# A change to a kernel

A Trainium2 kernel in Tile. Each change is traced through the code before it is run; then its result is given, and at the end why.

## The inputs

From the reference program:

~~~python
kernel_name = 'mk_decoder_postln_d1_seqx_r2_418d53'
~~~

The reference program's inputs, by name, type and shape:

~~~text
x: float32 [4, 1024, 512]
ctx_1024: float32 [4, 64, 512]
L0_attn_norm1_w: float32 [512]
L0_attn_norm2_w: float32 [512]
L0_attn_in_proj_w: float32 [2048, 512]
L0_attn_conv_w: float32 [1024, 1, 4]
L0_attn_conv_b: float32 [1024]
L0_attn_x_proj_w: float32 [64, 1024]
L0_attn_dt_proj_w: float32 [1024, 32]
L0_attn_dt_proj_b: float32 [1024]
L0_attn_A_log: float32 [1024, 16]
L0_attn_D: float32 [1024]
L0_attn_out_proj_w: float32 [512, 1024]
L0_attn_w1: float32 [2048, 512]
L0_attn_w2: float32 [2048, 512]
L0_attn_w3: float32 [512, 2048]
L0_xattn_Wq: float32 [512, 512]
L0_xattn_bq: float32 [512]
L0_xattn_Wk: float32 [512, 512]
L0_xattn_bk: float32 [512]
L0_xattn_Wv: float32 [512, 512]
L0_xattn_bv: float32 [512]
L0_xattn_Wo: float32 [512, 512]
L0_xattn_bo: float32 [512]
L0_xattn_w1: float32 [64, 3]
L0_xattn_b1: float32 [64]
L0_xattn_w2: float32 [64, 64]
L0_xattn_b2: float32 [64]
L0_xattn_w3: float32 [1, 64]
L0_xattn_b3: float32 [1]
L0_ffn_W: float32 [512, 512]
L0_ffn_b: float32 [512]
L0_ffn_R: float32 [8, 512]
L0_ffn_A: float32 [8, 16, 512]
L0_ffn_B: float32 [8, 512, 16]
~~~

## The kernel

This version passes the check below. Parts that the changes do not touch are left out, as marked.

~~~python
import math
from contextlib import ExitStack
import numpy as np
import concourse.bass as bass
import concourse.tile as tile
from concourse import mybir
from concourse.masks import make_identity
F32 = mybir.dt.float32
F32R = mybir.dt.float32r
I32 = mybir.dt.int32
AF = mybir.ActivationFunctionType
ALU = mybir.AluOpType
# ... lines 13 to 35 left out
    "th": (1, 0),
    "tl": (1, 0),
    "wh": (1, 2),
    "wl": (1, 3),
    "b": [(2, 2), (2, 2), (3, 2), (3, 2), (6, 2), (6, 3), (7, 2), (7, 3)],
    "d1": (1, 1),
    "d2": (1, 3),
    "d3": (2, 1),
    "d4": (2, 2),
    "d5": [(3, 0), (3, 1)],
    "d6": [(3, 2), (4, 2)],
    "nm": [(1, 0), (1, 1), (2, 1), (2, 1)],
    "nr": (2, 2),
    "nx": [(5, 0), (5, 0), (5, 1), (5, 1)],
    "t": [(5, 1), (6, 1), (7, 1), (7, 3)],
}
CP = {
    "S0": {
        "load": -6, "keys": 5.5, "turn": [0, 0.3], "turn_hi": [0.6, 0.9], "turn_lo": [0.7, 1.0],
        "query": [2, 3, 4, 5], "query_add": [2.6, 3.6, 4.6, 5.6], "query_hi": [2.7, 3.7, 4.7, 5.7],
        "query_lo": [2.8, 3.8, 4.8, 5.8], "score": [8, 9, 10, 11],
        "less_max": [8.6, 9.6, 10.6, 11.6], "exps": [9.1, 10.1, 11.1, 12.1],
        "sum": [9.5, 10.5, 11.5, 12.5], "square": [9.8, 10.8, 11.8, 12.8],
        "sum2": [10.2, 11.2, 12.2, 13.2],
    },
    "E0": {
        "totals": 13.4, "features": 13.8, "features_copy": 14.0, "hidden1": 14.2, "gelu1": 14.4,
        "hidden2": 14.8, "gelu2": 15.0, "hidden3": 15.3, "clip": 15.5, "invert": 15.7,
    },
    "S": {
        "load": 6.8063, "keys": 13.2591, "turn": [11.7268, 13.579], "turn_hi": [13.3906, 13.8672],
        "turn_lo": [14.0622, 14.1685], "query": [14.885, 15.9939, 16.7565, 17.0963],
        "query_add": [15.3845, 16.3112, 17.5378, 18.8758],
        "query_hi": [15.4284, 16.7679, 17.8624, 19.4106],
        "query_lo": [15.7642, 17.2924, 21.0613, 19.4657],
        "score": [19.2696, 19.556, 21.2694, 23.1372],
        "less_max": [19.9832, 21.7357, 23.7924, 25.1397],
        "exps": [22.0141, 24.0528, 24.6468, 26.0563], "sum": [22.3978, 24.612, 25.7066, 26.5579],
        "square": [23.9057, 25.0461, 26.2896, 26.5673], "sum2": [24.2256, 25.9739, 26.677, 27.0318],
    },
    "E": {
        "totals": 27.3869, "features": 28.0937, "features_copy": 28.1834, "hidden1": 29.2515,
        "gelu1": 29.3064, "hidden2": 29.5237, "gelu2": 29.6579, "hidden3": 29.9955, "clip": 30.0201,
        "invert": 30.1705,
    },
    "A": {
        "load": 4.8073, "add_bo": [8.0175, 12.0199], "turn_d": [0.0, 0.3522, 1.5891, 2.5962],
        "exps": [1.3946, 1.9853, 3.1101, 3.472], "exps_hi": [1.669, 2.573, 3.4271, 5.2048],
        "exps_lo": [2.2436, 3.2868, 3.8313, 5.6916], "products": [2.8256, 4.7221, 4.8703, 6.5875],
        "numerators": [6.918, 8.1017], "invert": 7.3055, "invert_hi": 7.498, "invert_lo": 7.7828,
        "spread": [7.9918, 8.0174], "divide": [8.2038, 8.3973], "heads_hi": [8.7996, 9.4637],
        "heads_lo": [9.4194, 9.5751], "project": [11.0471, 11.4318],
        "project_add": [11.9255, 12.6361], "moments": [12.2801, 12.8953], "norm_r": 13.9379,
        "norm_x": [15.3091, 15.6071], "turn": [15.9897, 16.0545], "turn_hi": [16.6463, 16.7919],
        "turn_lo": [17.1958, 17.3038], "add_fb": [16.6538, 18.8527],
        "dense": [17.5047, 17.7125, 18.1517, 18.9751], "dense_low": [17.8862, 20.3368],
        "dense_add": [17.9063, 20.5641], "route1": 20.7324, "route2": 20.9151, "route3": 21.5002,
        "route4": 22.338, "turn_g": 22.7185, "split_g": 23.9458, "lora": [25.8335, 25.8436],
        "lora_add": [25.8719, 26.843], "moments2": [27.7427, 28.6662], "norm_r2": 29.8869,
        "norm_x2": [31.4522, 32.0695],
    },
    "V": -1.8160467800000006,
}
EARLY = ('load', 'keys', 'turn', 'turn_hi', 'turn_lo', 'query', 'query_add', 'query_hi', 'query_lo')
LATE = ('score', 'less_max', 'exps', 'sum', 'square', 'sum2')
DE = (1, 1, 1, 2, 3)
NP = {
    "h": (2, 2),
    "s": (3, 3),
    "r": (4, 0),
    "a": (4, 2),
    "x": [(6, 1), (6, 1), (7, 1), (7, 1)],
    "t": 8,
    "u": (1, 2),
    "l": (1, 3),
    "g": [(1, 2), (2, 3), (1, 3), (2, 3), (3, 3)],
    "f": (2, 2),
    "m": (3, 2),
    "q": (4, 3),
    "z": [(9, 3), (9, 3), (10, 3), (10, 3)],
# ... lines 116 to 121 stand in the diff
H, DK, SK = 16, 32, 64
E, R = 8, 16
ER = E * R
V_N1, V_N2, V_CW, V_CB, V_DTB, V_D, V_BQ, V_BK = 0, 4, 8, 40, 48, 56, 64, 68
V_ALL = 72
def f32(t):
    return t.bitcast(F32)
def split(nc, hi, lo, x, eng=None):
    nc.scalar.copy(hi, x)
    (eng or nc.vector).tensor_tensor(lo, x, f32(hi), ALU.subtract)
def mm3(nc, ps, s, m, start, stop, **kw):
    nc.tensor.matmul(ps, s[0], m[0], start=start, stop=False, **kw)
    nc.tensor.matmul(ps, s[0], m[1], start=False, stop=False, **kw)
    nc.tensor.matmul(ps, s[1], m[0], start=False, stop=stop, **kw)
def rsqrt(nc, pool, out, v, tag):
    shape = list(out.shape)
    r = pool.tile(shape, F32, tag=tag + "r", name="rs_r")
    w = pool.tile(shape, F32, tag=tag + "w", name="rs_w")
    nc.scalar.activation(r, v, AF.Ln)
    nc.scalar.activation(r, r, AF.Exp, scale=-0.5)
    nc.vector.tensor_tensor(w, v, r, ALU.mult)
    nc.vector.tensor_tensor(w, w, r, ALU.mult)
    nc.vector.tensor_scalar(w, w, -0.5, 1.5, ALU.mult, ALU.add)
    nc.vector.tensor_tensor(out, r, w, ALU.mult)
def rsqrt_v(nc, pool, out, v, tag):
    shape = list(out.shape)
    r = pool.tile(shape, F32, tag=tag + "r", name="rs_r")
    w = pool.tile(shape, F32, tag=tag + "w", name="rs_w")
    nc.vector.tensor_scalar(w.bitcast(I32), v.bitcast(I32), 1, None, ALU.logical_shift_right)
    nc.vector.tensor_scalar(
        r.bitcast(I32), w.bitcast(I32), -1.0, float(0x5F3759DF), ALU.mult, ALU.add
    )
    nc.vector.tensor_scalar(v, v, -0.5, None, ALU.mult)
    for i in range(3):
        nc.vector.tensor_tensor(w, r, r, ALU.mult)
        nc.vector.tensor_tensor(w, w, v, ALU.mult)
        nc.vector.scalar_tensor_tensor(out if i == 2 else r, w, 1.5, r, ALU.add, ALU.mult)
def rsqrt_p(nc, pool, out, v, tag):
    shape = list(out.shape)
    r = pool.tile(shape, F32, tag=tag + "r", name="rs_r")
    w = pool.tile(shape, F32, tag=tag + "w", name="rs_w")
    nc.gpsimd.tensor_scalar(
        r.bitcast(I32), v.bitcast(I32), -0.5, float(0x5F3759DF), ALU.mult, ALU.add
    )
    for i in range(3):
        nc.gpsimd.tensor_tensor(w, r, r, ALU.mult)
        nc.gpsimd.tensor_tensor(w, w, v, ALU.mult)
        nc.gpsimd.tensor_scalar(w, w, -0.5, 1.5, ALU.mult, ALU.add)
        nc.gpsimd.tensor_tensor(out if i == 2 else r, r, w, ALU.mult)
def moment(nc, pool, mv, x, tag):
    six = pool.tile([P, 6], F32, tag=tag + "six", name="six")
    nc.vector.bn_stats(six, x)
    nc.vector.bn_aggr(mv, six)
def moments(nc, pool, x, tag):
    n = x.shape[1]
    mv = pool.tile([P, n, 2], F32, tag=tag + "mv", name="mv")
    for t in range(n):
        moment(nc, pool, mv[:, t], x[:, t], tag)
    return mv
def rms_scale(nc, pool, mv, tag, rsqrt=rsqrt):
    n = mv.shape[1]
    v = pool.tile([P, n], F32, tag=tag + "v", name="rms_v")
    nc.vector.tensor_tensor(v, mv[:, :, 0], mv[:, :, 0], ALU.mult)
    nc.vector.scalar_tensor_tensor(v, v, 1e-5, mv[:, :, 1], ALU.add, ALU.add)
    r = pool.tile([P, n], F32, tag=tag + "rs", name="rms_r")
    rsqrt(nc, pool, r, v, tag)
    return r
def layer_norm(nc, pool, x, tag, rsqrt=rsqrt):
    mv = moments(nc, pool, x, tag)
    n = x.shape[1]
    v = pool.tile([P, n], F32, tag=tag + "v", name="ln_v")
    nc.vector.tensor_scalar(v, mv[:, :, 1], 1e-5, None, ALU.add)
    r = pool.tile([P, n], F32, tag=tag + "rs", name="ln_r")
    rsqrt(nc, pool, r, v, tag)
    for t in range(n):
        nc.vector.tensor_scalar(
            x[:, t], x[:, t], mv[:, t, 0:1], r[:, t : t + 1], ALU.subtract, ALU.mult
        )
def tokens(d, c, t=T):
    return d[c * t : (c + 1) * t].rearrange("(t p) d -> p t d", p=P)
def steps(units):
    for u in units:
        u()
        yield
def weave(*streams):
    streams = list(streams)
    while streams:
        for s in list(streams):
            if next(s, streams) is streams:
# ... lines 211 to 241 left out
class Slots:
    def __init__(self):
        self.now, self.due = 0, {}
    def at(self, d, phase, f, *args):
        self.due.setdefault((self.now + d, phase), []).append(lambda: f(*args))
    def run(self, phase):
        for f in self.due.pop((self.now, phase), ()):
            f()
def in_proj(nc, pp, w, at, xn):
    ps = pp.tile([P, T], F32, tag="mm", name="ps_in")
# ... lines 252 to 260 left out
def mamba_in(tc, cn, a, dr, sx):
# ... lines 262 to 264 left out
    slots = Slots()
    at, run = slots.at, slots.run
    with ExitStack() as ctx:
# ... lines 268 to 343 left out
                ps = pp.tile([P, T], F32, tag="mm", name="ps_t")
# ... lines 345 to 426 left out
                ps = pp.tile([P, NT, P], F32, tag="mm", name="ps_c")
# ... lines 428 to 484 left out
        def slot(c, j):
            run(0)
            if c < NC:
                now[0].conv(j)
            run(1)
            if c < NC:
                now[0].gate(j)
            run(2)
            if c < NC:
                if j == 0 and c + 1 < NC:
                    n = now[1] = Step(c + 1)
# ... lines 496 to 503 left out
                if j == KI - 1:
                    now.pop(0)
                    now.append(None)
            run(3)
            slots.now += 1
        nc = tc.nc
        now = [Step(0), None]
        for t in range(NT):
            now[0].moments(t)
        now[0].scale()
        for t in range(NT):
            now[0].normed(t)
        for k in range(KD):
            now[0].turn(k)
            for d in range(2):
                for i in range(4):
                    run(i)
                slots.now += 1
# ... lines 522 to 534 left out
        while n < 9:
            slot(NC, n)
            n += 1
    def rest():
        n = 9
        while slots.due:
            slot(NC, n)
            n += 1
            yield
    return rest()
def scan_mlp(tc, cn, a, dr, before, bx, then):
# ... lines 546 to 549 left out
    with ExitStack() as ctx, ExitStack() as sx:
# ... lines 551 to 560 left out
        class Step:
# ... lines 562 to 578 left out
                )
            def times_b(self, jp):
                if jp == 0:
                    self.hs = dp.tile([P, GJ, T], F32, tag="hs", name="hs")
                nc.gpsimd.tensor_tensor(
                    self.hs[:, 2 * jp : 2 * jp + 2], pks[self.g, jp, 1],
                    bs[self.k].to_broadcast([P, 2, T]), ALU.mult,
                )
            def exp(self, i):
                j = GJ * self.half + i
                self.da[i] = pd.tile([P, T], F32, tag="da", name="da")
                nc.scalar.activation(
                    self.da[i], pks[self.g, i // 2, 0][:, i % 2], AF.Exp,
                    scale=cn["aneg"][:, j, self.n : self.n + 1],
                )
            def scan(self, i):
                h = self.hs[:, i]
                nc.vector.tensor_tensor_scan(
                    h, self.da.pop(i), h, 0.0, ALU.mult, ALU.add
                )
            def first_decay(self):
                js = slice(GJ * self.half, GJ * self.half + GJ)
                m = firsts[self.g] = cp.tile([P, GJ, NS], F32, tag="first", name="first", bufs=2)
                dt0 = cn["dt0"][:, self.c // 2, js].unsqueeze(2).to_broadcast([P, GJ, NS])
                nc.gpsimd.tensor_tensor(m, cn["aneg"][:, js], dt0, ALU.mult)
                nc.scalar.activation(m, m, AF.Exp)
            def first_carry(self):
                m = firsts[self.g]
                js = slice(GJ * self.half, GJ * self.half + GJ)
                nc.gpsimd.tensor_tensor(m, m, carry[:, js], ALU.mult)
            def carry_in(self, jp):
                m = firsts[self.g]
                for i in range(2 * jp, 2 * jp + 2):
                    h = self.hs[:, i, 0:1]
                    nc.scalar.activation(
                        h, h, AF.Identity, bias=m[:, i, self.n : self.n + 1]
                    )
            def carry(self):
                if self.first:
                    j = GJ * self.half
                    nc.scalar.copy(carry[:, j : j + GJ, self.n], self.hs[:, :, T - 1])
            def turn(self, t):
                self.ps = ph.tile([P, GJ, P], F32, tag="h", name="ps_h")
                for i in range(GJ):
                    nc.tensor.transpose(self.ps[:, i], self.hs[:, i, t * P : (t + 1) * P], ident)
            def times_c(self, t):
                c = cts[self.c][:, t, self.n : self.n + 1]
                ps = self.ps.rearrange("p i d -> p (i d)")
                if self.n == 0:
                    acc = accs[self.g, t] = ap.tile([P, GJ * P], F32, tag="acc", name="acc")
                    nc.scalar.activation(acc, ps, AF.Copy, scale=c)
                elif (self.n, t) in AS or self.n in JS:
                    acc = accs[self.g, t]
                    hc = yp.tile([P, GJ * P], F32, tag="hc", name="hc", bufs=6)
                    nc.scalar.activation(hc, ps, AF.Copy, scale=c)
                    if self.n not in JS:
                        at(1, 3, nc.gpsimd.tensor_tensor, acc, acc, hc, ALU.add)
                    else:
                        hcs.setdefault((self.g, t), []).append(hc)
                else:
                    acc = accs[self.g, t]
                    nc.vector.scalar_tensor_tensor(acc, ps, c, acc, ALU.mult, ALU.add)
            def load_uz(self, i, eng):
                jp, jj = divmod(GJ * self.half + i, 2)
                uz = uzs[self.g, i] = yp.tile([P, 2, T], F32, tag="uz", name="uz")
                eng.dma_start(uz, dr["pk"][self.c][jp][:, jj, 2:4])
            def end(self):
                for i in range(GJ):
                    y = []
                    for e, f in zip(
                        NP["e"],
                        (self.turn_back, self.add_u, self.times_z),
                    ):
                        at(e[0] + 3 * i, e[1], f, i, y)
            def turn_back(self, i, y):
                ps = ph.tile([P, NT, P], F32, tag="h", name="ps_y")
                for t in range(NT):
                    parts = [accs[self.g, t], *hcs[self.g, t]]
                    for x in parts:
                        nc.tensor.matmul(
# ... lines 659 to 664 stand in the diff
                nc.vector.scalar_tensor_tensor(
                    y[1], uzs[self.g, i][:, 0], cn["dhalf"][:, GJ * self.half + i :][:, 0:1], y[0],
                    ALU.mult, ALU.add,
                )
            def times_z(self, i, y):
                nc.gpsimd.tensor_tensor(y[1], y[1], uzs.pop((self.g, i))[:, 1], ALU.mult)
                jp, jj = divmod(GJ * self.half + i, 2)
                at(1, 3, nc.scalar.dma_start, dr["y"][self.c][jp][:, jj], y[1])
                if i < 2:
                    at(1, 3, self.load_uz, i + 2, nc.scalar)
        def at(d, phase, f, *args):
            due.setdefault((now[0] + d, phase), []).append(lambda: f(*args))
        def run(phase):
            for f in due.pop((now[0], phase), ()):
                f()
        class Mlp:
            def __init__(self, c):
                self.c = c
                self.h = xp.tile([P, NT, D], F32, tag="h", name="h", bufs=2)
                nc.sync.dma_start(self.h, tokens(a["x"], c))
                self.ws, self.ps, self.gs = {}, {}, {}
            def out_proj(self):
                self.ss = sm.tile([P, NT], F32, tag="ss", name="ss")
                self.r = sm.tile([P, NT], F32, tag="nr", name="nr")
                hn = [gp.tile([P, 2, T], F32R, tag="gs", name="hn", bufs=6) for i in range(2)]
                self.hn = [f32(hn[t // 2][:, t % 2]) for t in range(NT)]
                ys, ws = [], []
                for jp in range(KI // 2):
                    ys.append(f32(wp.tile([P, 2, T], F32R, tag="w12", name="wy")))
                    nc.sync.dma_start(ys[jp], dr["y"][self.c][jp])
                    ws.append(f32(wp.tile([P, 2, D], F32R, tag="w3", name="wo", bufs=6)))
                    nc.sync.dma_start(ws[jp], a["w_out"][:, 2 * jp : 2 * jp + 2])
                for t in range(NT):
                    ps = pp.tile([P, D], F32, tag="mm", name="ps_o")
                    for j in range(KI):
                        jp, jj = divmod(j, 2)
                        nc.tensor.matmul(
                            ps, ys[jp][:, jj, t * P : (t + 1) * P], ws[jp][:, jj],
                            start=j == 0, stop=j == KI - 1,
                        )
                        if j == KI - 1:
                            at(*NP["h"], self.norm_h, t, ps)
                            at(*NP["s"], self.norm_sq, t)
                            at(*NP["a"], self.norm_add, t)
                            if t == NT - 1:
                                at(*NP["r"], self.norm_r)
# ... lines 711 to 717 stand in the diff
                )
            def norm_sq(self, t):
                sq = gp.tile([P, D], F32, tag="g", name="sq")
                nc.scalar.activation(sq, self.hn[t], AF.Square, accum_out=self.ss[:, t : t + 1])
            def norm_r(self):
                nc.gpsimd.tensor_scalar(
                    self.ss, self.ss, 1.0 / D, 1e-5, ALU.mult, ALU.add
                )
                rsqrt_p(nc, sm, self.r, self.ss, "n")
            def norm_x(self, t):
                nc.scalar.activation(
                    self.hn[t], self.hn[t], AF.Copy, scale=self.r[:, t : t + 1]
                )
            def norm_add(self, t):
                nc.gpsimd.tensor_tensor(self.h[:, t], self.h[:, t], self.hn[t], ALU.add)
            def turns(self):
# ... lines 734 to 740 stand in the diff
                        xp.tile([P, KD, T], F32R, tag=f"xn{i}", name=f"xn{i}") for i in range(2)
                    ]
                ps = pp.tile([P, T], F32, tag="mm", name="ps_t")
                for t in range(NT):
                    nc.tensor.transpose(
                        ps[:, t * P : (t + 1) * P],
                        self.hn[t][:, k * P : (k + 1) * P], ident,
                    )
                at(*NP["u"], self.turn_hi, k, ps)
                at(*NP["l"], self.turn_lo, k, ps)
            def turn_hi(self, k, ps):
                w = cn["pvec"][:, V_N2 + k : V_N2 + k + 1]
                nc.scalar.activation(self.xn[0][:, k], ps, AF.Copy, scale=w)
            def turn_lo(self, k, ps):
                w = cn["pvec"][:, V_N2 + k : V_N2 + k + 1]
                nc.vector.scalar_tensor_tensor(
                    self.xn[1][:, k], ps, w, f32(self.xn[0][:, k]), ALU.mult, ALU.subtract
                )
            def product(self, f, i):
                if i == 0:
                    w3 = wp.tile([P, 2, D], F32R, tag="w3", name="w3", bufs=6)
                    nc.sync.dma_start(f32(w3), dr["w3"][f])
                    self.ws[f] = w3
                    self.gs[f] = (
                        gp.tile([P, T], F32, tag="g", name="g"),
                        gp.tile([P, 2, T], F32R, tag="gs", name="gs", bufs=6),
                    )
                w = wp.tile([P, 2, KD, P], F32R, tag="w12", name="w12")
                nc.sync.dma_start(
                    f32(w), dr["w12"][f // 4][:, i, :, :, f % 4 * P : (f % 4 + 1) * P]
                )
                self.ps[f, i] = pp.tile([P, T], F32, tag="mm", name="ps_ab")
                for k in range(KD):
                    mm3(
                        nc, self.ps[f, i], (w[:, 0, k], w[:, 1, k]),
# ... lines 776 to 785 stand in the diff
                    nc.scalar.activation(g, self.ps[f, 0], AF.Tanh, scale=0.5)
                elif i == 1:
                    nc.vector.scalar_tensor_tensor(
                        g, g, 1.0, self.ps[f, 0], ALU.add, ALU.mult
                    )
                elif i == 2:
                    nc.vector.tensor_tensor(g, g, self.ps[f, 1], ALU.mult)
                elif i == 3:
                    nc.scalar.copy(s[:, 0], g)
                else:
                    nc.gpsimd.tensor_tensor(s[:, 1], g, f32(s[:, 0]), ALU.subtract)
            def out(self, q):
                fs = range(q * FG, (q + 1) * FG)
                if q == KF // FG - 1:
                    self.end()
                for t in range(NT):
                    s = slice(t * P, (t + 1) * P)
                    ps = pp.tile([P, D], F32, tag="mm", name="ps_m")
                    for f in fs:
                        g, w3 = self.gs[f][1], self.ws[f]
                        mm3(
                            nc, ps, (g[:, 0, s], g[:, 1, s]), (w3[:, 0], w3[:, 1]),
                            f == fs[0], f == fs[-1],
                        )
                        if f == fs[-1]:
                            at(*NP["f"], self.sum_x, t, ps)
                            if q == KF // FG - 1:
                                at(*NP["m"], self.end_moment, t)
                                if t == NT - 1:
# ... lines 815 to 821 stand in the diff
                    if f == at_f and start:
                        other = start()
                        yield from until(GJ * 2 * NS * (other.c + 1) + 18)
                    for i in range(2):
                        yield from self.product(f, i)
                        if other and f == at_f and i == 0:
                            yield from other.out_proj()
                    if f % FG == 0 and f:
                        yield from self.out(f // FG - 1)
                if other:
                    yield from other.turns()
                else:
                    yield from until(now[0] + 4)
                yield from self.out(KF // FG - 1)
                return other
            def sum_x(self, t, ps):
                nc.vector.scalar_tensor_tensor(
                    self.h[:, t], ps, 0.5, self.h[:, t], ALU.mult, ALU.add
                )
            def end(self):
                self.mv = sm.tile([P, NT, 2], F32, tag="nmv", name="mv")
                self.r = sm.tile([P, NT], F32, tag="nrs", name="ln_r")
                self.nb = sm.tile([P, NT], F32, tag="nb", name="nb")
            def end_moment(self, t):
                moment(nc, sm, self.mv[:, t], self.h[:, t], "n")
            def end_r(self):
                eng, rsqrt = (nc.vector, rsqrt_v) if self.c == NC - 1 else (nc.gpsimd, rsqrt_p)
                v = sm.tile([P, NT], F32, tag="nv", name="ln_v")
                eng.tensor_scalar(v, self.mv[:, :, 1], 1e-5, None, ALU.add)
                rsqrt(nc, sm, self.r, v, "n")
                eng.tensor_tensor(self.nb, self.mv[:, :, 0], self.r, ALU.mult)
                eng.tensor_scalar(self.nb, self.nb, -1.0, None, ALU.mult)
            def end_x(self, t):
                if self.c == NC - 1 and t % 2:
                    nc.vector.tensor_scalar(
                        self.h[:, t], self.h[:, t], self.r[:, t : t + 1], self.nb[:, t : t + 1],
                        ALU.mult, ALU.add,
                    )
                else:
                    nc.scalar.activation(
                        self.h[:, t], self.h[:, t], AF.Identity, scale=self.r[:, t : t + 1],
                        bias=self.nb[:, t : t + 1],
                    )
                if t == NT - 1:
# ... lines 866 to 872 stand in the diff
            before, this, nxt = (step(i) for i in (k - 1, k, k + 1))
            run(0)
            if q == 0 and step(k + 2):
                step(k + 2).load_b()
            after = step(k - k % NS + NS)
            if after and (k % NS, q) in LOADS:
                for jp, i in LOADS[k % NS, q]:
                    after.load(jp, i)
                if (k % NS, q) == (8, 0):
                    after.load_c()
            if after and not after.first and q == 0:
                if k % NS == 8:
                    after.first_decay()
                elif k % NS == 9:
                    after.first_carry()
            if q == 1 and this and this.n == 12:
                this.load_uz(0, nc.sync)
                this.load_uz(1, nc.sync)
            if before:
                if q == 0:
                    before.carry()
                before.turn(q)
            run(1)
            other()
            run(2)
            if this:
                this.scan(q)
            ahead = this if q < 2 else nxt
            if ahead:
                if q % 2 == 0 and not ahead.first:
                    ahead.carry_in(1 - q // 2)
                ahead.exp((q + 2) % GJ)
            if before:
                before.times_c(q)
                if q == GJ - 1 and before.n == NS - 1:
                    before.end()
            if nxt and q < 2:
                nxt.times_b(q)
            run(3)
            now[0] += 1
        for jp in range(2):
            for i in range(2):
                step(0).load(jp, i)
        step(0).load_c()
        for k in range(2):
            step(k).load_b()
        for jp in range(2):
            step(0).times_b(jp)
        for i in range(2):
            step(0).exp(i)
        for k in range(2 * NS):
            for q in range(GJ):
                quarter(k, q, lambda: q % 2 or next(before, None))
        assert next(before, 0) == 0
        bx.close()
        wp = ctx.enter_context(open_pool(tc, "b_w", bufs=5, side="right"))
        xp = ctx.enter_context(open_pool(tc, "b_x", bufs=1, side="right"))
        gp = ctx.enter_context(open_pool(tc, "b_g", bufs=2, side="right"))
        sm = ctx.enter_context(open_pool(tc, "b_sm", bufs=2, side="right"))
        pp = ctx.enter_context(open_pool(tc, "b_p", bufs=3, space=PSUM, side="right"))
# ... lines 933 to 946 stand in the diff
            yield from mlp.turns()
        def stream():
            yield from until(GJ * 2 * NS + 18)
            mlp = Mlp(0)
            yield from first(mlp)
            for c in range(NC - 1):
                mlp = yield from mlp.run((lambda: Mlp(c + 1)) if c < NC - 2 else None)
        def last():
            mlp = Mlp(NC - 1)
# ... lines 956 to 962 stand in the diff
        def alone(gen, rate=2):
            more = True
            while more is not None or due:
                run(0)
                run(1)
                for _ in range(rate):
                    more = next(gen, None)
                    if not more:
                        break
                run(2)
                run(3)
                now[0] += 1
                if now[0] % 2:
                    yield
        for _ in alone(gen):
            pass
        sx.close()
        weave(alone(last()), then(pin, pp))
class Attention:
    TA = 256
    def __init__(self, tc, cn, a, dr, out):
        self.tc, self.nc, self.cn, self.a, self.dr, self.out = tc, tc.nc, cn, a, dr, out
        self.events, self.done, self.pn, self.pa, self.count = [], {}, None, None, 0
    def pool(self, ctx, name, bufs, **kw):
        return ctx.enter_context(open_pool(self.tc, name, bufs, **kw))
    def constants(self, cp):
        nc = self.nc
        isq = 1.0 / math.sqrt(DK)
        self.sel = cp.tile([P, 4], F32, tag="sel", name="sel")
        self.cols = cp.tile([P, 3, 3], F32, tag="cols", name="cols")
        self.tri = cp.tile([P, E, E], F32, tag="tri", name="tri")
        self.heads = cp.tile([P, H // 2, 48], F32R, tag="heads", name="heads")
        self.back = cp.tile([48, 4, P], F32R, tag="back", name="back")
        self.kbd = cp.tile([P, 2, 4, 4, SK], F32R, tag="kb", name="kb")
        nc.gpsimd.memset(self.sel, 0.0)
        for g in range(4):
            nc.gpsimd.memset(self.sel[32 * g : 32 * g + 32, g : g + 1], 1.0)
        nc.gpsimd.memset(self.cols, 0.0)
        for i, v in enumerate((isq / (L * SK), isq / L, 1.0 / ((SK - 1) * L))):
            nc.gpsimd.memset(self.cols[:, i, i : i + 1], v)
        nc.gpsimd.memset(self.tri, 0.0)
        for e in range(1, E):
            nc.gpsimd.memset(self.tri[:, e, 0:e], 1.0)
        nc.gpsimd.memset(f32(self.heads), 0.0)
        for h in range(2):
            for q in range(H // 2):
                for g in range(3):
                    at = 16 * g + 2 * q + h
                    nc.gpsimd.memset(f32(self.heads[64 * h : 64 * h + 64, q, at : at + 1]), 1.0)
        nc.gpsimd.memset(f32(self.back), 0.0)
        for r in (0, 32):
            nc.vector.tensor_copy(
                self.back[r : r + 16].rearrange("p a (b c) -> p (a b) c", c=DK),
                self.cn["ident"][r : r + 16, r : r + 16].unsqueeze(2).to_broadcast([16, H, DK]),
            )
        nc.gpsimd.memset(f32(self.kbd), 0.0)
    def start(self, ctx, pin, mm):
        self.pin, self.mm = pin, mm
        nc, a, dr, pvec = self.nc, self.a, self.dr, self.cn["pvec"]
        cp = self.pool(ctx, "c_c", 1)
        self.wq = wq = [cp.tile([P, KD, D], F32R, tag=f"wq{i}", name=f"wq{i}") for i in range(2)]
        self.tw1 = cp.tile([3, 64], F32, tag="tw1", name="tw1")
        self.tw2 = cp.tile([64, 67], F32, tag="tw2", name="tw2")
        self.tw3 = cp.tile([64, P], F32, tag="tw3", name="tw3")
        self.tb3 = cp.tile([P, 1], F32, tag="tb3", name="tb3")
        self.ksum = cp.tile([P, 4, B], F32, tag="ksum", name="ksum")
        for _ in range(7):
            yield
        with ExitStack() as kx:
            kv = self.pool(kx, "c_kv", 1)
            ctx2 = kv.tile([P, KD, B, 2, SK], F32, tag="ctx2", name="ctx2")
            wk = kv.tile([P, KD, D], F32, tag="wk", name="wk")
            wv = kv.tile([P, KD, D], F32, tag="wv", name="wv")
            bv = kv.tile([P, D], F32, tag="bv", name="bv")
            for i in range(2):
                nc.sync.dma_start(
                    ctx2[:, :, :, i], a["ctxT"].rearrange("p k (b s) -> p k b s", b=B)
                )
            nc.sync.dma_start(wk, a["wk"])
            nc.sync.dma_start(wv, a["wv"])
# ... lines 1043 to 1048 left out
            yield
            for hb in range(4):
                ps = mm.tile([P, T], F32, tag="mm", name="ps_k")[:, 0 : B * SK]
# ... lines 1052 to 1064 left out
                if hb % 2:
                    yield
            for b in range(B):
                ps = mm.tile([P, T], F32, tag="mm", name="ps_v")
# ... lines 1069 to 1078 left out
                yield
            for k in range(KD):
                load_split(nc, kv, wq[0][:, k], wq[1][:, k], a["wq"][:, k], nc.gpsimd)
            yield
# ... lines 1083 to 1096 left out
        for n in range(11 * 4 + 8):
            self.emit(n)
            yield
# ... lines 1100 to 1138 left out
    def emit(self, upto=None):
        now = sorted(e for e in self.events if upto is None or e[0] < upto)
        self.events = [e for e in self.events if not (upto is None or e[0] < upto)]
        for _, _, f, args in now:
# ... lines 1143 to 1201 left out
        ps = (att.pa or att.mm).tile([P, 2, 256], F32, tag="mm", name="ps_x")
# ... lines 1203 to 1311 left out
            else att.mm.tile([P, 4, H], F32, tag="mm", name="ps_e")
# ... lines 1313 to 1389 left out
        ps = self.pt[hb] = att.pa.tile([P, 2, 256], F32, tag="mm", name="ps_d")
# ... lines 1391 to 1451 left out
        ps = self.ps[h] = att.pa.tile([P, 2, 256], F32, tag="mm", name="ps_rep")
# ... lines 1453 to 1505 left out
            self.p0[t] = att.pa.tile([P, T], F32, tag="mm", name="ps_b0")
            self.p1[t] = att.pa.tile([P, T], F32, tag="mm", name="ps_b1")
# ... lines 1508 to 1566 left out
        self.pg = att.pa.tile([P, 2, P], F32, tag="mm", name="ps_gh")
# ... lines 1568 to 1626 left out
        before = mamba_in(tc, cn, a, dr, bx)
# ... lines 1628 to 1691 left out
~~~

## The check

Each version is built for the chip and then run in the instruction-level simulator with its race detector on. The run must end, and the outputs must be finite and agree with the reference within bounds. A version can fail by a data race, a semaphore race, a deadlock, NaN or inf, wrong values, a read of memory that it has not written, or a refusal by the build. The simulator fills memory that was never written with NaN and refuses most reads of bytes that still belong to an earlier tile. Tile gives a tile its slot at its first write; tiles of one tag take their slots in the order in which the code first writes them, while other ready work may be reordered; a deadlock over slots is found when the kernel is built.

## Change 1, to the kernel above

~~~diff
--- before.py
+++ after.py
@@ -116,6 +116,8 @@
     "e": [(2, 1), (3, 2), (4, 3)],
 }
 LOADS = {(8, 0): [(0, 1), (0, 0)], (14, 1): [(1, 1)], (15, 0): [(1, 0)]}
+MM3, MM32, TURNS, TURN = 0.70, 0.86, 0.5, 0.109
+PACE = 1.37
 FG = 4
 AS = {(n, t) for n in range(1, 15) for t in range(4) if (4 * (n - 1) + t) * 16 % 56 < 16}
 JS = (15,)
@@ -659,6 +661,7 @@
                             ps[:, t], x[:, i * P : (i + 1) * P], ident, is_transpose=True,
                             start=x is parts[0], stop=x is parts[-1],
                         )
+                        turned[0] += 1
                 y.append(ps.rearrange("p i d -> p (i d)"))
             def add_u(self, i, y):
                 y.append(yp.tile([P, T], F32, tag="y", name="y", bufs=4))
@@ -711,7 +714,7 @@
                                 for e in range(NT):
                                     at(*NP["x"][e], self.norm_x, e)
                                 self.ready = now[0] + NP["t"]
-                        yield 1
+                        yield MM32
             def norm_h(self, t, ps):
                 nc.vector.scalar_tensor_tensor(
                     self.hn[t], ps, 0.5, self.h[:, t], ALU.mult, ALU.add
@@ -734,7 +737,7 @@
                 yield from until(self.ready)
                 for k in range(KD):
                     self.turn(k)
-                    yield 1
+                    yield TURNS
             def turn(self, k):
                 if k == 0:
                     self.xn = [
@@ -776,10 +779,10 @@
                         (self.xn[0][:, k], self.xn[1][:, k]), k == 0, k == KD - 1,
                     )
                     if k < KD - 1:
-                        yield 1
+                        yield MM3
                 for s in range(2) if i == 0 else range(2, 5):
                     at(*NP["g"][s], self.gate, f, s)
-                yield 1
+                yield MM3
             def gate(self, f, i):
                 g, s = self.gs[f]
                 if i == 0:
@@ -815,7 +818,7 @@
                                     at(*NP["q"], self.end_r)
                                     for e in range(NT):
                                         at(*NP["z"][e], self.end_x, e)
-                        yield 1
+                        yield MM3
             def run(self, start=None, at_f=13):
                 other = None
                 for f in range(KF):
@@ -866,7 +869,7 @@
                     nc.sync.dma_start(tokens(dr["x1"][self.c], 0), self.h)
         n = NC * 2 * NS
         all_steps = [Step(k) for k in range(n)]
-        due, now = {}, [0]
+        due, now, turned = {}, [0], [0]
         def step(k):
             return all_steps[k] if 0 <= k < n else None
         def quarter(k, q, other):
@@ -933,14 +936,17 @@
         def until(slot):
             while now[0] < slot:
                 yield 0
-        def paced(gen, rate):
+        def paced(gen):
             had = [0.0]
             def go():
-                had[0] += rate
-                while had[0] >= 1:
-                    had[0] -= 1
-                    if not next(gen, 0):
+                had[0] += PACE - TURN * turned[0]
+                turned[0] = 0
+                while had[0] > 0:
+                    cost = next(gen, 0)
+                    if not cost:
                         had[0] = 0.0
+                    else:
+                        had[0] -= cost
             return go
         def first(mlp):
             yield from mlp.out_proj()
@@ -956,7 +962,7 @@
             yield from first(mlp)
             yield from mlp.run()
         gen = stream()
-        m = paced(gen, 1.9)
+        m = paced(gen)
         for k in range(2 * NS, n + 2):
             for q in range(GJ):
                 quarter(k, q, m)
~~~

### Trace

1. The hunks, in order.
 - Hunk 1 adds `MM3, MM32, TURNS, TURN = 0.70, 0.86, 0.5, 0.109` and `PACE = 1.37`. No memory is touched.
 - Hunk 2 counts PE transposes of `turn_back` in `turned[0]`. The PSUM tag "h" is unchanged.
 - Hunk 3: `out_proj` yields `MM32` instead of 1 (PSUM tag "mm", tags "w12", "w3", "gs").
 - Hunk 4: `turns` yields `TURNS` (PSUM tag "mm", SBUF tags "xn0", "xn1").
 - Hunk 5: `product` yields `MM3` (tags "mm", "xn0", "xn1", "w12").
 - Hunk 6: `out` yields `MM3`.
 - Hunk 7: `turned` is created as `[0]`.
 - Hunk 8: `paced` spends a budget of costs in place of counting units.
 - Hunk 9: `m = paced(gen)`.
 No operand, shape or tag changes. What changes is which slot each unit is written in.

2. Names. `turned` is created beside `due, now` in `scan_mlp`, and `turn_back` is a method of a class inside that function, so the closure finds it. `turned[0] += 1` mutates a list element, so it needs no nonlocal declaration. The generators run by `alone` test `if not more`. The values 0.7, 0.86 and 0.5 are all truthy, so `alone` still takes two units per slot and breaks only on 0 or None. This closes.

3. How many units can one slot now take? In `go`, `had[0]` is at most 0 at entry, since the loop runs until it is not positive or a 0 resets it. The budget is therefore at most 1.37.
 - With cost 0.70: 1.37, 0.67, -0.03, two units.
 - With cost 0.86: 1.37, 0.51, -0.35, two units.
 - With cost 0.5: 1.37, 0.87, 0.37, -0.13, three units.
 The old version kept `had` below 1 and added 1.9, so it never took more than two. Only a slot with a unit of `turns` can now take three units.

4. `out_proj`. Its delayed work is `norm_h` at (2, 2), `norm_sq` at (3, 3), `norm_add` at (4, 2), `norm_r` at (4, 0), and `norm_x` at (6, 1) and (7, 1). All these offsets are counted from the slot of the last matmul of a `t`. For the last `t`, `norm_sq` at +3 phase 3 precedes `norm_r` at +4 phase 0, and `norm_add` at +4 precedes `norm_x` at +7. `turns` waits by `yield from until(self.ready)` with `ready` at +8, after +7. The pace cannot break this chain, because each link is a slot number. This closes.

5. `turns` and its consumers. The question: are the `xn` columns always written in the code before `product` reads them? `turn(k)` writes only PSUM. The writes of `xn` come from `at(*NP["u"], self.turn_hi, k, ps)` with "u" = (1, 2), and `at(*NP["l"], self.turn_lo, k, ps)` with "l" = (1, 3). So for `turn(k)` in slot s, `xn[0][:, k]` is written in slot s+1 phase 2 and `xn[1][:, k]` in slot s+1 phase 3. In `quarter` the order is `run(1)`, `other()`, `run(2)`, ..., `run(3)`. A unit of the stream in slot s+1 is therefore written before either of them, and a reader of column k has to be in slot s+2 or later.

6. The old pace. `turn(0)` to `turn(3)`, then `product(0, 0)` with k = 0 to 3, are eight consecutive units. The reader of column k lies exactly four units after `turn(k)`. At no more than two units per slot, four units are at least two slots, so the reader is in slot s+2 or later. The old bound holds exactly, with no margin.

7. The new pace, first Mlp. While `until(self.ready)` yields 0, `go` sets `had[0] = 0.0`. In slot s = `ready`, does `turned[0]` lower the budget? `turn_back` runs only after `end()`, called at `before.n == NS - 1` with `q == GJ - 1`. Taking NS = 16 and GJ = 4 (the lines that set them are left out, but `JS = (15,)` and four quarters fit), one such end is in slot 131, with its turns in slots 133, 136, 139 and 142. The next is in slot 195. The stream starts at `until(GJ * 2 * NS + 18)` = 146. With KI = 8 and NT = 4, `out_proj` has 32 units at about 1.59 per slot, so it ends near 166, and `ready` is near 174. No `turn_back` is near, so the budget is the full 1.37.
 - Slot s: `turn(0)` leaves 0.87, `turn(1)` leaves 0.37, `turn(2)` leaves -0.13.
 - Slot s+1: the budget is -0.13 + 1.37 = 1.24. `turn(3)` leaves 0.74, which is positive, so the generator continues.

8. What is the next unit? `first` ends with `yield from mlp.turns()`, and `stream` goes straight to `mlp.run(...)`. With f = 0 the start branch is not taken, and `product(0, 0)` begins. Nothing waits between them. Its first unit issues `mm3` with `(self.xn[0][:, k], self.xn[1][:, k])` at k = 0 and leaves 0.04. That is still positive, so the unit with k = 1 follows and leaves -0.66. Both are in slot s+1, inside `other()`. `turn_hi(0)`, `turn_lo(0)` and those for k = 1 wait in `due[(s+1, 2)]` and `due[(s+1, 3)]`, which `run(2)` and `run(3)` pop afterwards.

9. Could anything have written these tiles already? `self.xn` is created in `turn(0)` from tags "xn0" and "xn1". Its printed writers are `turn_hi` and `turn_lo` alone. For the first Mlp no earlier tile of these tags exists in the printed code, and the new tiles have had no write at all. The matmuls of k = 0 and k = 1 precede the first write in program order. Tile derives waits from accesses already traced, so it has no write to make the reader wait for. The later write would instead be ordered after the read. The read is therefore of a tile never written, without a slot or with NaN bytes.

10. The other users. For later chunks, `other.turns()` is followed by `yield from self.out(KF // FG - 1)`, NT × FG = 16 units, before the next `product`. That is well over two slots. The last chunk runs under `alone` at rate 2, which keeps the bound of step 6. Only the first chunk fails.

11. PSUM slots. Three turns in one slot fill the three buffers of "mm", and `turn(3)` needs the buffer of `turn(0)`, whose readers are written later in slot s+1. The old pace also wrote `turn(3)` before `turn_hi(0)` and `turn_lo(0)` left the same slot's later phases free: they stood at slot s+1 phases 2 and 3, and `turn(3)` stood in `other()` of s+1. Those readers depend on `turn(0)` alone and run on ScalarE and VectorE, so no cycle appears here.

12. Weighing. The read of `xn` before any write follows from fixed numbers in the builder's Python and is independent of engine timing. It is met as the code is traced or at those matmuls. NaN in an output would only be its consequence. The forecast is a read of unwritten memory in `product(0, 0)` of the first Mlp.

Verdict before the run: it reads memory that it has not written, or goes out of bounds (chance of passing: 4 in 100).

### Result

The version deadlocked.

~~~text
DeadlockException: Deadlock detected!
Tile h_11549 (needed by I-11550, InstDMACopy from kernel.py::687) is waiting for a slot of tag 'h' (without tag= or offset=, a tile's tag is its name) of pool 'b_x' (bufs=2); all of that tag's slots are held by h_6564, h_8727.
Tile pk1_7259 (needed by I-7260, InstDMACopy from kernel.py::572) is waiting for a slot of tag 'pk1' (without tag= or offset=, a tile's tag is its name) of pool 'b_k' (bufs=3); all of that tag's slots are held by pk1_5893, pk1_6185, pk1_6780.
Tile pk0_7324 (needed by I-7325, InstDMACopy from kernel.py::572) is waiting for a slot of tag 'pk0' (without tag= or offset=, a tile's tag is its name) of pool 'b_k' (bufs=3); all of that tag's slots are held by pk0_5895, pk0_6219, pk0_6782.
Tile c_10579 (needed by I-10580, InstDMACopy from kernel.py::576) is waiting for a slot of tag 'c' (without tag= or offset=, a tile's tag is its name) of pool 'b_b' (bufs=2); all of that tag's slots are held by c_5897, c_8103.
Tile w12_7244 (needed by I-7245, InstDMACopy from kernel.py::772) is waiting for a slot of tag 'w12' (without tag= or offset=, a tile's tag is its name) of pool 'b_w' (bufs=5); all of that tag's slots are held by w12_7023, w12_7069, w12_7118, w12_7158, w12_7203.
Tile w3_7795 (needed by I-7796, InstDMACopy from kernel.py::765) is waiting for a slot of tag 'w3' (without tag= or offset=, a tile's tag is its name) of pool 'b_w' (bufs=6); all of that tag's slots are held by w3_7019, w3_7114, w3_7199, w3_7288, w3_7376, w3_7681.
Tile ps_t_7014 (needed by I-7015, InstMatmult from kernel.py::231) is waiting for a slot of tag 'mm' of pool 'b_p' (bufs=3); all of that tag's slots are held by ps_t_6989, ps_t_6994, ps_t_6999.
Tile hs_7082 (needed by I-7083, InstTensorTensor from kernel.py::231) is waiting for a slot of tag 'hs' (without tag= or offset=, a tile's tag is its name) of pool 'b_d' (bufs=3); all of that tag's slots are held by hs_6860, hs_6909, hs_6979.
[cut]
~~~

## Trying a fix

Steps 7 to 9 found the early read. ps_t_7014 fits turn(3), w3_7019 and w12_7023 the product behind it. Step 11 missed the ring: turn_hi(0) waits for that premature matmul, whose PSUM tile queues behind ps_t_7014, which needs ps_t_6989 released by turn_hi(0). The repair must restore two units per slot.

~~~diff
--- before.py
+++ after.py
@@ -942,5 +942,7 @@
                 had[0] += PACE - TURN * turned[0]
                 turned[0] = 0
-                while had[0] > 0:
+                for _ in range(2):
+                    if had[0] <= 0:
+                        break
                     cost = next(gen, 0)
                     if not cost:
~~~

At two units per slot, column k is read four units after turn(k), hence at least two slots later, after both writes. The cap also protects the last out: without it, packed turns could bring the f = 15 matmul before gate 4 at (3, 3). Costs and PACE stay, and alone is untouched. Unspent credit is bounded by the four turns. The remaining risk is slot pressure or an ordering fault from the changed interleaving elsewhere, including left-out code. Chance of passing: 86 in 100.

The patched version passed the check.

The run confirms that a cap of two units per slot removes the deadlock; it does not isolate the ring, and the patched version was not run on a chip. The patch cures the fault and gives up packing a third turn into a slot, so `TURNS` now acts through carried credit. Releasing `ps_t_6989` also takes `turn_lo(0)`. That the last `out` reads f = 15 rests on a left-out `KF`, and the count of four turns rests on a left-out `KD`. The repair need not be a cap: a two-slot wait at the end of `turns` would also put the readers after the delayed writes, but it was not run.

## Why change 1 failed

Tile orders conflicting accesses as the code writes them, so a read written ahead of its delayed write makes that write wait for the read; tiles of one tag are first written in code order. Together these turned the inverted read into a ring over slots here, because the early matmul and the turns share the tag "mm". Before the change, `while had[0] >= 1` at rate 1.9 allowed at most two units per slot, and the four units from a turn to its reader then spanned two slots.

On a chip. The build stops while the instructions are being ordered, so no program exists and nothing reaches a chip.

The trace in hindsight. Steps 3 to 8 found the inversion correctly. Step 11 went wrong: it said "Those readers depend on `turn(0)` alone" and "no cycle appears here". That ignored what they write. Step 9 had already stated that "The later write would instead be ordered after the read". Step 11 was also wrong about the old pace of the first chunk: from a reset `had[0]`, a rate of 1.9 gave one unit in slot s and two in each of the next two slots, so `turn(3)` stood in slot s+2, after `turn_hi(0)` and `turn_lo(0)` in slot s+1.

The missing check was where the early matmul writes: `self.ps[f, i] = pp.tile([P, T], F32, tag="mm", name="ps_ab")`, in a pool opened with `bufs=3`, the same tag as the turns.

Step 12 then ranked the unwritten read first, "met as the code is traced or at those matmuls", without checking whether the instructions could be ordered at all. A deadlock over slots is found when the kernel is built, before any read could return NaN.

Step 10 counted only the distance from the turns to the next `product`. It did not count the distance from the last `product`, whose gates write what the following `out` reads, to that `out`, which packed turns also shorten, so its "Only the first chunk fails" was not shown. The cap in the patched version keeps two units per slot for that path too.

To carry over. When a pacing change moves a consumer ahead of its delayed producer in program order, treat the producer's write as waiting for that read, and follow that edge through the slots of the tiles both sides use before forecasting an unwritten read.
